# A change to a kernel

A Trainium2 kernel in Tile. Each change is traced through the code before it is run; then its result is given, and at the end why.

## The kernel

This version passes the check below.

~~~python
from contextlib import ExitStack
import concourse.bass as bass
import concourse.tile as tile
from concourse import mybir
from concourse.bass import ts
from concourse.masks import make_identity, make_upper_triangular
from concourse._compat import with_exitstack
F32 = mybir.dt.float32
U32 = mybir.dt.uint32
AF = mybir.ActivationFunctionType
ALU = mybir.AluOpType
AX = mybir.AxisListType
@with_exitstack
def kernel_body(
    ctx: ExitStack,
    tc: tile.TileContext,
    x: bass.AP,
    Wq: bass.AP,
    Wk: bass.AP,
    Wv: bass.AP,
    Wb: bass.AP,
    conv_q_w: bass.AP,
    conv_k_w: bass.AP,
    conv_v_w: bass.AP,
    rms_w: bass.AP,
    Wo: bass.AP,
    gate_w: bass.AP,
    w1: bass.AP,
    w2: bass.AP,
    w3: bass.AP,
    out: bass.AP,
):
    nc = tc.nc
    P = 128
    B, L, DM = x.shape
    KC = DM // P
    E, _, FH = w1.shape
    H = Wb.shape[1]
    D = DM // H
    NP = H // 2
    KW = conv_q_w.shape[2]
    NT = 4
    TB = NT * P
    NBLK = L // TB
    EG = 512 // FH
    EPS = 1e-5
    const = ctx.enter_context(tc.tile_pool(name="const", bufs=1))
    blk = ctx.enter_context(tc.tile_pool(name="blk", bufs=2))
    wk = ctx.enter_context(tc.tile_pool(name="wk", bufs=2))
    sm = ctx.enter_context(tc.tile_pool(name="sm", bufs=4))
    ps = ctx.enter_context(tc.tile_pool(name="ps", bufs=2, space=bass.MemoryType.PSUM))
    xv = x.rearrange("b (n t p) d -> b n p t d", p=P, t=NT)
    ov = out.rearrange("b (n t p) d -> b n p t d", p=P, t=NT)
    gate_sb = const.tile([P, KC, E], F32, name="gate_sb")
    nc.scalar.dma_start(gate_sb, gate_w.rearrange("(kc p) e -> p kc e", p=P))
    w1_sb = const.tile([P, KC, E, FH], F32, name="w1_sb")
    w3_sb = const.tile([P, KC, E, FH], F32, name="w3_sb")
    w2_sb = const.tile([P, E, DM], F32, name="w2_sb")
    for kc in range(KC):
        nc.scalar.dma_start(w1_sb[:, kc], w1[:, ts(kc, P), :].rearrange("e p f -> p e f"))
        nc.gpsimd.dma_start(w3_sb[:, kc], w3[:, ts(kc, P), :].rearrange("e p f -> p e f"))
    nc.scalar.dma_start(w2_sb, w2.rearrange("e f d -> f e d"))
    wp_sb = const.tile([P, 3, KC, DM], F32, name="wp_sb")
    cw_sb = const.tile([P, 3 * KC, KW], F32, name="cw_sb")
    for i, (w, cw) in enumerate(((Wk, conv_k_w), (Wq, conv_q_w), (Wv, conv_v_w))):
        nc.scalar.dma_start(wp_sb[:, i], w.rearrange("(kc p) m -> p kc m", p=P))
        nc.scalar.dma_start(
            cw_sb[:, i * KC : (i + 1) * KC, :], cw.rearrange("(kc p) o j -> p kc (o j)", p=P)
        )
    wb_sb = const.tile([P, KC, H], F32, name="wb_sb")
    nc.scalar.dma_start(wb_sb, Wb.rearrange("(kc p) h -> p kc h", p=P))
    wo_sb = const.tile([P, KC, DM], F32, name="wo_sb")
    nc.scalar.dma_start(wo_sb, Wo.rearrange("(kc p) m -> p kc m", p=P))
    rw_sb = const.tile([P, 1], F32, name="rw_sb")
    for i in range(P // D):
        nc.scalar.dma_start(rw_sb[ts(i, D), :], rms_w.rearrange("(d o) -> d o", o=1))
    nc.vector.tensor_scalar_mul(wo_sb, wo_sb, rw_sb)
    ident = const.tile([P, P], F32, name="ident")
    make_identity(nc, ident)
    causal = const.tile([P, P], F32, name="causal")
    make_upper_triangular(nc, causal, val=1.0, diag=True)
    low1 = const.tile([P, P // 2, 2], F32, name="low1")
    nc.gpsimd.memset(low1, 0.0)
    nc.gpsimd.affine_select(
        out=low1.rearrange("p a b -> p (a b)"),
        in_=low1.rearrange("p a b -> p (a b)"),
        compare_op=ALU.not_equal,
        fill=-1.0,
        base=-1,
        pattern=[[-1, P]],
        channel_multiplier=1,
    )
    nc.gpsimd.memset(low1[:, :, 1:2], 0.0)
    low1 = low1.rearrange("p a b -> p (a b)")
    up = {}
    m = 2
    while m < P:
        nb = P // (2 * m)
        u = const.tile([P, nb, 2, m], F32, name=f"up{m}")
        nc.gpsimd.memset(u, 1.0)
        uf = u.rearrange("p a b c -> p (a b c)")
        for base, sign in ((0, 1), (m - 1, -1)):
            nc.gpsimd.affine_select(
                out=uf,
                in_=uf,
                compare_op=ALU.is_ge,
                fill=0.0,
                base=base,
                pattern=[[-sign * 2 * m, nb], [0, 2 * m]],
                channel_multiplier=sign,
            )
        nc.gpsimd.memset(u[:, :, 0, :], 0.0)
        up[m] = uf
        m *= 2
    ones2 = const.tile([P, 2], F32, name="ones2")
    nc.gpsimd.memset(ones2, 0.0)
    for i in range(2):
        nc.gpsimd.memset(ones2[ts(i, D), i : i + 1], 1.0)
    iota_e = const.tile([P, E], F32, name="iota_e")
    nc.gpsimd.iota(
        iota_e,
        pattern=[[1, E]],
        base=0,
        channel_multiplier=0,
        allow_small_or_imprecise_dtypes=True,
    )
    euler = const.tile([P, 1], F32, name="euler")
    nc.gpsimd.memset(euler, 2.718281828459045)
    reuler = const.tile([P, 1], F32, name="reuler")
    nc.gpsimd.memset(reuler, 0.36787944117144233)
    mhalf = const.tile([P, 1], F32, name="mhalf")
    nc.gpsimd.memset(mhalf, -0.5)
    khalf = const.tile([P, 2, H], F32, name="khalf")
    nc.gpsimd.memset(khalf[:, 0, :], 0.5)
    nc.gpsimd.memset(khalf[:, 1, :], -0.5)
    S, carry = [], []
    kz = const.tile([P, H, TB], F32, name="kz")
    nc.gpsimd.memset(kz, 0.0)
    for b in range(B):
        s_b = const.tile([P, NP, P], F32, name=f"S_{b}")
        nc.gpsimd.memset(s_b, 0.0)
        S.append(s_b)
        c_b = sm.tile([P, 3 * KC, KW - 1], F32, tag="carry", name=f"carry_{b}")
        nc.gpsimd.memset(c_b, 0.0)
        carry.append(c_b)
    def mm(o, lhsT, rhs, start=True, stop=True):
        nc.tensor.matmul(o, lhsT=lhsT, rhs=rhs, start=start, stop=stop)
    def layernorm_T(xt, u):
        st = sm.tile([P, NT, 6], F32, tag="st", name=f"st_{u}")
        mv = sm.tile([P, NT, 2], F32, tag="mv", name=f"mv_{u}")
        for t in range(NT):
            nc.vector.bn_stats(st[:, t, :], xt[:, t, :])
        for t in range(NT):
            nc.vector.bn_aggr(mv[:, t, :], st[:, t, :])
        ve = sm.tile([P, NT], F32, tag="ve", name=f"ve_{u}")
        nc.vector.tensor_scalar_add(ve, mv[:, :, 1], EPS)
        rs = sm.tile([P, NT], F32, tag="rs", name=f"rs_{u}")
        nc.gpsimd.tensor_tensor(rs, ve, mhalf.to_broadcast([P, NT]), ALU.pow)
        xn = blk.tile([P, NT, DM], F32, tag="xn", name=f"xn_{u}")
        for t in range(NT):
            nc.vector.tensor_scalar(
                xn[:, t, :], xt[:, t, :], mv[:, t, 0:1], rs[:, t : t + 1], ALU.subtract, ALU.mult
            )
        return transposed(xn, "xT", u, 3)
    def transposed(a, tag, u, bufs):
        aT = blk.tile([P, KC, TB], F32, tag=tag, name=f"{tag}_{u}", bufs=bufs)
        for kc in range(KC):
            pt = ps.tile([P, TB], F32, tag="tr", name=f"pt{tag}_{u}_{kc}")
            for t in range(NT):
                nc.tensor.transpose(pt[:, ts(t, P)], a[:, t, ts(kc, P)], ident)
            if kc % 2 == 0:
                nc.scalar.copy(aT[:, kc, :], pt)
            else:
                nc.vector.tensor_copy(aT[:, kc, :], pt)
        return aT
    def ffn(xt, dst, u):
        xT = layernorm_T(xt, u)
        yield 1.0
        plg = ps.tile([P, NT, E], F32, tag="y", name=f"plg_{u}")
        for t in range(NT):
            for kc in range(KC):
                mm(plg[:, t, :], xT[:, kc, ts(t, P)], gate_sb[:, kc, :], kc == 0, kc == KC - 1)
        mx = sm.tile([P, NT], F32, tag="mx", name=f"mx_{u}")
        nc.vector.tensor_reduce(mx, plg, AX.X, ALU.max)
        lx = sm.tile([P, NT, E], F32, tag="lx", name=f"lx_{u}")
        nc.vector.tensor_tensor(
            lx, plg, mx.unsqueeze(2).to_broadcast([P, NT, E]), ALU.subtract
        )
        ex = sm.tile([P, NT, E], F32, tag="ex", name=f"ex_{u}")
        nc.gpsimd.tensor_tensor(
            ex.rearrange("p t e -> p (t e)"),
            euler.to_broadcast([P, NT * E]),
            lx.rearrange("p t e -> p (t e)"),
            ALU.pow,
        )
        se = sm.tile([P, NT], F32, tag="se", name=f"se_{u}")
        nc.vector.tensor_reduce(se, ex, AX.X, ALU.add)
        rse = sm.tile([P, NT], F32, tag="rse", name=f"rse_{u}")
        nc.vector.reciprocal(rse, se)
        m8 = sm.tile([P, NT, 8], F32, tag="m8", name=f"m8_{u}")
        i8 = sm.tile([P, NT, 8], U32, tag="i8", name=f"i8_{u}")
        for t in range(NT):
            nc.vector.max(m8[:, t, :], ex[:, t, :])
            nc.vector.max_index(i8[:, t, :], m8[:, t, :], ex[:, t, :])
        i2 = sm.tile([P, NT, 2], F32, tag="i2", name=f"i2_{u}")
        nc.vector.tensor_copy(i2, i8[:, :, 0:2])
        pk = sm.tile([P, NT, 2, E], F32, tag="pk", name=f"pk_{u}")
        nc.vector.tensor_tensor(
            pk,
            iota_e.unsqueeze(1).unsqueeze(1).to_broadcast([P, NT, 2, E]),
            i2.unsqueeze(3).to_broadcast([P, NT, 2, E]),
            ALU.is_equal,
        )
        sc = sm.tile([P, NT, E], F32, tag="sc", name=f"sc_{u}")
        nc.vector.tensor_tensor(sc, pk[:, :, 0, :], pk[:, :, 1, :], ALU.add)
        nc.vector.tensor_tensor(sc, sc, ex, ALU.mult)
        nc.vector.tensor_tensor(sc, sc, rse.unsqueeze(2).to_broadcast([P, NT, E]), ALU.mult)
        yield 1.0
        for t in range(NT):
            py = ps.tile([P, DM], F32, tag="y", name=f"py_{u}_{t}")
            for g in range(E // EG):
                p1 = ps.tile([P, EG, FH], F32, tag="fa", name=f"p1_{u}_{t}_{g}")
                p3 = ps.tile([P, EG, FH], F32, tag="fa", name=f"p3_{u}_{t}_{g}")
                for pp, ww in ((p1, w1_sb), (p3, w3_sb)):
                    for kc in range(KC):
                        mm(pp, xT[:, kc, ts(t, P)], ww[:, kc, ts(g, EG), :], kc == 0, kc == KC - 1)
                hs = wk.tile([P, EG, FH], F32, tag="hs", name=f"hs_{u}_{t}_{g}")
                hh = wk.tile([P, EG, FH], F32, tag="hh", name=f"hh_{u}_{t}_{g}")
                for j in range(EG):
                    e = g * EG + j
                    s_e = sc[:, t, e : e + 1]
                    nc.scalar.activation(hs[:, j, :], p1[:, j, :], AF.Silu, scale=s_e)
                    nc.vector.scalar_tensor_tensor(
                        hh[:, j, :], p3[:, j, :], s_e, hs[:, j, :], ALU.mult, ALU.mult
                    )
                pt = ps.tile([FH, EG, P], F32, tag="tr", name=f"ph_{u}_{t}_{g}")
                for j in range(EG):
                    nc.tensor.transpose(pt[:, j, :], hh[:, j, :], ident)
                hT = wk.tile([FH, EG, P], F32, tag="hT", name=f"hT_{u}_{t}_{g}")
                if g % 2 == 0:
                    nc.scalar.copy(hT, pt)
                else:
                    nc.vector.tensor_copy(hT, pt)
                for j in range(EG):
                    e = g * EG + j
                    mm(py, hT[:, j, :], w2_sb[:, e, :], e == 0, e == E - 1)
                yield 5.3
            nc.vector.scalar_tensor_tensor(
                dst[:, t, :], py, 0.5, xt[:, t, :], ALU.mult, ALU.add
            )
    def attention(b, xt, dst, u):
        xT = layernorm_T(xt, u)
        yield 1.0
        pb = ps.tile([P, NT, H], F32, tag="y", name=f"pb_{u}")
        for t in range(NT):
            for kc in range(KC):
                mm(pb[:, t, :], xT[:, kc, ts(t, P)], wb_sb[:, kc, :], kc == 0, kc == KC - 1)
        bl = sm.tile([P, NT * H], F32, tag="bl", name=f"bl_{u}")
        nc.vector.tensor_copy(bl, pb.rearrange("p t h -> p (t h)"))
        eb = sm.tile([P, NT, H], F32, tag="eb", name=f"eb_{u}")
        nc.gpsimd.tensor_tensor(
            eb.rearrange("p t h -> p (t h)"), reuler.to_broadcast([P, NT * H]), bl, ALU.pow
        )
        yield 1.0
        kq = blk.tile([P, NP, 2, TB], F32, tag="kq", name=f"kq_{u}")
        vT = blk.tile([P, NP, TB], F32, tag="vT", name=f"vT_{u}", bufs=1)
        sq = blk.tile([P, NP, 2, TB], F32, tag="sqr", name=f"sqr_{u}", bufs=1)
        c_old = carry[b]
        c_new = sm.tile([P, 3 * KC, KW - 1], F32, tag="carry", name=f"carry_{u}")
        carry[b] = c_new
        for i in range(3):
            for pr in range(NP):
                c = i * NP + pr
                pj = ps.tile([P, TB], F32, tag="fa", name=f"pj_{u}_{c}")
                for kc in range(KC):
                    mm(pj, wp_sb[:, i, kc, ts(pr, P)], xT[:, kc, :], kc == 0, kc == KC - 1)
                pre = wk.tile([P, KW - 1 + TB], F32, tag="pre", name=f"pre_{u}_{c}")
                nc.gpsimd.tensor_copy(pre[:, 0 : KW - 1], c_old[:, c, :])
                nc.scalar.copy(pre[:, KW - 1 :], pj)
                nc.gpsimd.tensor_copy(c_new[:, c, :], pre[:, TB:])
                cv = wk.tile([P, TB], F32, tag="cv", name=f"cv_{u}_{c}")
                nc.scalar.activation(cv, pj, AF.Copy, scale=cw_sb[:, c, KW - 1 : KW])
                for j in range(KW - 1):
                    nc.vector.scalar_tensor_tensor(
                        cv, pre[:, j : j + TB], cw_sb[:, c, j : j + 1], cv, ALU.mult, ALU.add
                    )
                if i == 2:
                    nc.scalar.activation(vT[:, pr, :], cv, AF.Silu)
                else:
                    y = kq[:, pr, i, :]
                    nc.scalar.activation(y, cv, AF.Silu)
                    nc.gpsimd.tensor_tensor(sq[:, pr, i, :], y, y, ALU.mult)
                if i == 0:
                    for j in range(2):
                        nc.gpsimd.tensor_copy(
                            kz[ts(j, D), 2 * pr + j, :], kq[ts(j, D), pr, 0, :]
                        )
                yield 1.7
        pn = ps.tile([P, NT, 2, H], F32, tag="y", name=f"pn_{u}")
        for t in range(NT):
            for i in range(2):
                for pr in range(NP):
                    mm(pn[:, t, i, ts(pr, 2)], sq[:, pr, i, ts(t, P)], ones2)
        ns = sm.tile([P, NT, 2, H], F32, tag="ns", name=f"ns_{u}")
        nc.vector.tensor_copy(ns[:, :, 0, :], pn[:, :, 0, :])
        nc.vector.tensor_scalar_mul(ns[:, :, 1, :], pn[:, :, 1, :], float(D))
        nr = sm.tile([P, NT, 2 * H], F32, tag="nr", name=f"nr_{u}")
        nc.gpsimd.tensor_tensor(
            nr,
            ns.rearrange("p t i h -> p t (i h)"),
            khalf.rearrange("p i h -> p (i h)").unsqueeze(1).to_broadcast([P, NT, 2 * H]),
            ALU.pow,
        )
        gk = sm.tile([P, NT, H], F32, tag="gk", name=f"gk_{u}")
        nc.vector.scalar_tensor_tensor(gk, eb, 1.0, ns[:, :, 0, :], ALU.add, ALU.mult)
        nc.vector.reciprocal(gk, gk)
        yield 2.0
        o1 = blk.tile([P, NT, H, D], F32, tag="o1", name=f"o1_{u}")
        def inverse(t):
            v = f"{u}_{t}"
            pt = ps.tile([P, 2, NP, P], F32, tag="tr", name=f"pkv_{v}")
            for pr in range(NP):
                nc.tensor.transpose(pt[:, 0, pr, :], kq[:, pr, 0, ts(t, P)], ident)
                nc.tensor.transpose(pt[:, 1, pr, :], vT[:, pr, ts(t, P)], ident)
            kt = wk.tile([P, NP, P], F32, tag="kt", name=f"kt_{v}")
            nc.scalar.copy(kt, pt[:, 0])
            vn = wk.tile([P, H, D], F32, tag="vn", name=f"vn_{v}")
            nc.vector.tensor_tensor(
                vn,
                pt[:, 1].rearrange("p r (j d) -> p (r j) d", d=D),
                nr[:, t, 0:H].unsqueeze(2).to_broadcast([P, H, D]),
                ALU.mult,
            )
            gs = wk.tile([P, H, P], F32, tag="gs", name=f"gs_{v}")
            at = wk.tile([P, H, P], F32, tag="at", name=f"at_{v}")
            for pr in range(NP):
                pg = ps.tile([P, 2, 2, P], F32, tag="at", name=f"pg_{v}_{pr}")
                for j in range(2):
                    mm(pg[:, j], kz[:, 2 * pr + j, ts(t, P)], kq[:, pr, :, ts(t, P)])
                for j in range(2):
                    h = 2 * pr + j
                    nc.scalar.activation(
                        gs[:, h, :], pg[:, j, 0, :], AF.Copy, scale=gk[:, t, h : h + 1]
                    )
                nc.vector.tensor_tensor(
                    at[:, ts(pr, 2), :],
                    pg[:, :, 1, :],
                    causal.unsqueeze(1).to_broadcast([P, 2, P]),
                    ALU.mult,
                )
            T = wk.tile([P, H, P], F32, tag="T", name=f"T1_{v}")
            nc.gpsimd.tensor_tensor(
                T, gs, low1.unsqueeze(1).to_broadcast([P, H, P]), ALU.mult
            )
            nc.gpsimd.tensor_tensor(
                T, T, ident.unsqueeze(1).to_broadcast([P, H, P]), ALU.add
            )
            ptt = ps.tile([P, H, P], F32, tag="at", name=f"ptt_{v}")
            for h in range(H):
                nc.tensor.transpose(ptt[:, h, :], T[:, h, :], ident)
            TT = wk.tile([P, H, P], F32, tag="TT", name=f"TT1_{v}")
            nc.scalar.copy(TT, ptt)
            yield 2.6
            m = 2
            while m < P:
                pp = ps.tile([P, H, P], F32, tag="at", name=f"pp_{v}_{m}")
                for h in range(H):
                    mm(pp[:, h, :], gs[:, h, :], TT[:, h, :])
                pm = wk.tile([P, H, P], F32, tag="pm", name=f"pm_{v}_{m}")
                nc.vector.tensor_tensor(
                    pm, pp, up[m].unsqueeze(1).to_broadcast([P, H, P]), ALU.mult
                )
                if 2 * m < P:
                    px = ps.tile([P, H, P], F32, tag="at", name=f"px_{v}_{m}")
                    for h in range(H):
                        mm(px[:, h, :], pm[:, h, :], T[:, h, :])
                pxt = ps.tile([P, H, P], F32, tag="at", name=f"pxt_{v}_{m}")
                for h in range(H):
                    mm(pxt[:, h, :], T[:, h, :], pm[:, h, :])
                if 2 * m < P:
                    T2 = wk.tile([P, H, P], F32, tag="T", name=f"T{m}_{v}")
                    nc.vector.tensor_tensor(T2, T, px, ALU.subtract)
                    T = T2
                TT2 = wk.tile([P, H, P], F32, tag="TT", name=f"TT{m}_{v}")
                nc.vector.tensor_tensor(TT2, TT, pxt, ALU.subtract)
                TT = TT2
                m *= 2
                yield 2.5
            tg = wk.tile([P, H, P], F32, tag="tg", name=f"tg_{v}")
            nc.gpsimd.tensor_tensor(
                tg, TT, gk[:, t, :].unsqueeze(2).to_broadcast([P, H, P]), ALU.mult
            )
            return kt, vn, at, tg
        def advance(t, kt, vn, at, tg):
            v = f"{u}_{t}"
            s_b = S[b]
            pks = ps.tile([P, NP, P], F32, tag="y", name=f"pks_{v}")
            for pr in range(NP):
                mm(pks[:, pr, :], kq[:, pr, 0, ts(t, P)], s_b[:, pr, :])
            r = wk.tile([P, H, D], F32, tag="r", name=f"r_{v}")
            nc.vector.tensor_tensor(
                r, vn, pks.rearrange("p r (j d) -> p (r j) d", d=D), ALU.subtract
            )
            pmid = ps.tile([P, H, D], F32, tag="y", name=f"pmid_{v}")
            for h in range(H):
                mm(pmid[:, h, :], tg[:, h, :], r[:, h, :])
            mid = wk.tile([P, H, D], F32, tag="mid", name=f"mid_{v}")
            nc.vector.tensor_copy(mid, pmid)
            po = ps.tile([P, H, D], F32, tag="y", name=f"po_{v}")
            for pr in range(NP):
                mm(
                    po[:, ts(pr, 2), :].rearrange("p j d -> p (j d)"),
                    kq[:, pr, 1, ts(t, P)],
                    s_b[:, pr, :],
                    True,
                    False,
                )
                for j in range(2):
                    h = 2 * pr + j
                    mm(po[:, h, :], at[:, h, :], mid[:, h, :], False, j == 1)
            nc.vector.tensor_tensor(
                o1[:, t], po, nr[:, t, H:].unsqueeze(2).to_broadcast([P, H, D]), ALU.mult
            )
            pds = ps.tile([P, NP, P], F32, tag="y", name=f"pds_{v}")
            for pr in range(NP):
                mm(
                    pds[:, pr, :],
                    kt[:, pr, :],
                    mid[:, ts(pr, 2), :].rearrange("p j d -> p (j d)"),
                )
            for j in range(2):
                s_j = s_b[ts(j, D), :, ts(j, D)]
                nc.vector.tensor_tensor(s_j, s_j, pds[ts(j, D), :, ts(j, D)], ALU.add)
        ready = None
        for t in range(NT):
            made = yield from inverse(t)
            if ready is not None:
                advance(*ready)
                yield 2.1
            ready = (t, *made)
        advance(*ready)
        yield 2.1
        osq = blk.tile([P, NT * H, D], F32, tag="osq", name=f"osq_{u}", bufs=1)
        of = o1.rearrange("p t h d -> p (t h) d")
        nc.gpsimd.tensor_tensor(osq, of, of, ALU.mult)
        ms = sm.tile([P, NT * H], F32, tag="ms", name=f"ms_{u}")
        nc.vector.tensor_reduce(ms, osq, AX.X, ALU.add)
        nc.vector.tensor_scalar(ms, ms, 1.0 / D, EPS, ALU.mult, ALU.add)
        rr = sm.tile([P, NT * H], F32, tag="rr", name=f"rr_{u}")
        nc.gpsimd.tensor_tensor(rr, ms, mhalf.to_broadcast([P, NT * H]), ALU.pow)
        on = blk.tile([P, NT, DM], F32, tag="osq", name=f"on_{u}", bufs=1)
        nc.gpsimd.tensor_tensor(
            on.rearrange("p t (h d) -> p (t h) d", d=D),
            of,
            rr.unsqueeze(2).to_broadcast([P, NT * H, D]),
            ALU.mult,
        )
        oT = transposed(on, "oT", u, 1)
        for t in range(NT):
            py = ps.tile([P, DM], F32, tag="y", name=f"pw_{u}_{t}")
            for kc in range(KC):
                mm(py, oT[:, kc, ts(t, P)], wo_sb[:, kc, :], kc == 0, kc == KC - 1)
            nc.vector.tensor_tensor(dst[:, t, :], xt[:, t, :], py, ALU.add)
        yield 4.0
    items = [(b, n) for n in range(NBLK) for b in range(B)]
    x0, x1, x2 = {}, {}, {}
    def load(s):
        if s < len(items):
            b, n = items[s]
            x0[s] = blk.tile([P, NT, DM], F32, tag="x0", name=f"x0_{s}", bufs=2)
            nc.sync.dma_start(x0[s], xv[b, n])
    def ffns(s):
        if s >= 2:
            i = s - 2
            b, n = items[i]
            res = blk.tile([P, NT, DM], F32, tag="res", name=f"res_{i}", bufs=1)
            yield from ffn(x2.pop(i), res, f"b{i}")
            nc.sync.dma_start(ov[b, n], res)
        if s < len(items):
            x1[s] = blk.tile([P, NT, DM], F32, tag="x1", name=f"x1_{s}", bufs=2)
            yield from ffn(x0.pop(s), x1[s], f"a{s}")
    def attn(s):
        i = s - 1
        if 0 <= i < len(items):
            x2[i] = blk.tile([P, NT, DM], F32, tag="x2", name=f"x2_{i}", bufs=2)
            yield from attention(items[i][0], x1.pop(i), x2[i], f"c{i}")
    load(0)
    for s in range(len(items) + 2):
        load(s + 1)
        todo = [[0.0, attn(s)], [0.0, ffns(s)]]
        while todo:
            k = min(range(len(todo)), key=lambda k: todo[k][0])
            try:
                todo[k][0] += next(todo[k][1])
            except StopIteration:
                del todo[k]
_INS = [
    "L0_attn_x",
    "L0_attn_Wq",
    "L0_attn_Wk",
    "L0_attn_Wv",
    "L0_attn_Wb",
    "L0_attn_conv_q_w",
    "L0_attn_conv_k_w",
    "L0_attn_conv_v_w",
    "L0_attn_rms_w",
    "L0_attn_Wo",
    "L0_ffn_gate_w",
    "L0_ffn_w1",
    "L0_ffn_w2",
    "L0_ffn_w3",
]
_OUTS = [((2, 4096, 256), "float32")]
def kernel(**inputs):
    import numpy as _np
    import concourse.bacc as _bacc
    import concourse.tile as _tile
    from concourse import mybir as _mybir
    from concourse.bass_utils import run_bass_kernel_spmd as _run
    nc = _bacc.Bacc("TRN2", target_bir_lowering=False, num_devices=1)
    arrays, args = {}, []
    for name in _INS:
        a = _np.ascontiguousarray(inputs[name])
        arrays[f"in_{name}_dram"] = a
        args.append(
            nc.dram_tensor(
                f"in_{name}_dram", a.shape, _mybir.dt.from_np(a.dtype), kind="ExternalInput"
            ).ap()
        )
    for i, (shape, dtype) in enumerate(_OUTS):
        dt = _mybir.dt.from_np(_np.dtype(dtype))
        args.append(nc.dram_tensor(f"out_{i}_dram", shape, dt, kind="ExternalOutput").ap())
    with _tile.TileContext(nc) as tc:
        kernel_body(tc, *args)
    r = _run(nc, [arrays], core_ids=[0])
    got = tuple(r.results[0][f"out_{i}_dram"] for i in range(len(_OUTS)))
    return got[0]
~~~

## The check

Each version is built for the chip and then run in the instruction-level simulator with its race detector on. The run must end, and the outputs must be finite and agree with the reference within bounds. A version can fail by a data race, a semaphore race, a deadlock, NaN or inf, wrong values, a read of memory that it has not written, or a refusal by the build. The simulator fills memory that was never written with NaN and refuses most reads of bytes that still belong to an earlier tile. Tile gives a tile its slot at its first write; tiles of one tag take their slots in the order in which the code first writes them, while other ready work may be reordered; a deadlock over slots is found when the kernel is built. The race detector takes semaphore waits and drains, with what follows from them, as order. Queue order serves between TensorE's matmuls and transposes, except in the row-tile case below; on another engine it does not order a compute instruction's write after an earlier compute instruction's read, whatever the distance. It also counts as data races, when nothing orders them, two engines on one PSUM bank and 32-partition quadrant, reads included; two matmuls from different row tiles of one tiling mode into one bank and quadrant; and two Pool instructions in which different Q7 cores both read or both write the same 16 partitions, the cores being counted from each operand's start partition. A wait on an engine's compute instruction covers its earlier compute instructions. Most reads of SBUF or PSUM bytes last written under another tensor's name are refused, padding included.

## Change 1, to the kernel above

~~~diff
--- before.py
+++ after.py
@@ -6,6 +6,7 @@
 from concourse.masks import make_identity, make_upper_triangular
 from concourse._compat import with_exitstack
 F32 = mybir.dt.float32
+I32 = mybir.dt.int32
 U32 = mybir.dt.uint32
 AF = mybir.ActivationFunctionType
 ALU = mybir.AluOpType
@@ -42,24 +43,30 @@
     NT = 4
     TB = NT * P
     NBLK = L // TB
-    EG = 512 // FH
     EPS = 1e-5
+    GB = 4
+    GT = GB * NT
+    NTL = (2 * GT * P + E * (P - 1)) // P
+    NTL += NTL % 2
     const = ctx.enter_context(tc.tile_pool(name="const", bufs=1))
     blk = ctx.enter_context(tc.tile_pool(name="blk", bufs=2))
     wk = ctx.enter_context(tc.tile_pool(name="wk", bufs=2))
     sm = ctx.enter_context(tc.tile_pool(name="sm", bufs=4))
     ps = ctx.enter_context(tc.tile_pool(name="ps", bufs=2, space=bass.MemoryType.PSUM))
+    dram = ctx.enter_context(tc.tile_pool(name="dram", bufs=1, space=bass.MemoryType.DRAM))
     xv = x.rearrange("b (n t p) d -> b n p t d", p=P, t=NT)
     ov = out.rearrange("b (n t p) d -> b n p t d", p=P, t=NT)
     gate_sb = const.tile([P, KC, E], F32, name="gate_sb")
     nc.scalar.dma_start(gate_sb, gate_w.rearrange("(kc p) e -> p kc e", p=P))
-    w1_sb = const.tile([P, KC, E, FH], F32, name="w1_sb")
-    w3_sb = const.tile([P, KC, E, FH], F32, name="w3_sb")
-    w2_sb = const.tile([P, E, DM], F32, name="w2_sb")
-    for kc in range(KC):
-        nc.scalar.dma_start(w1_sb[:, kc], w1[:, ts(kc, P), :].rearrange("e p f -> p e f"))
-        nc.gpsimd.dma_start(w3_sb[:, kc], w3[:, ts(kc, P), :].rearrange("e p f -> p e f"))
-    nc.scalar.dma_start(w2_sb, w2.rearrange("e f d -> f e d"))
+    WROW = 2 * KC * FH + DM
+    wcat = dram.tile([E * P, WROW], F32, name="wcat")
+    wv = wcat.rearrange("(e p) c -> p e c", p=P)
+    for i, w in enumerate((w1, w3)):
+        for kc in range(KC):
+            nc.scalar.dma_start(
+                wv[:, :, ts(i * KC + kc, FH)], w[:, ts(kc, P), :].rearrange("e p f -> p e f")
+            )
+    nc.scalar.dma_start(wv[:, :, 2 * KC * FH :], w2.rearrange("e f d -> f e d"))
     wp_sb = const.tile([P, 3, KC, DM], F32, name="wp_sb")
     cw_sb = const.tile([P, 3 * KC, KW], F32, name="cw_sb")
     for i, (w, cw) in enumerate(((Wk, conv_k_w), (Wq, conv_q_w), (Wv, conv_v_w))):
@@ -117,13 +124,20 @@
     for i in range(2):
         nc.gpsimd.memset(ones2[ts(i, D), i : i + 1], 1.0)
     iota_e = const.tile([P, E], F32, name="iota_e")
-    nc.gpsimd.iota(
-        iota_e,
-        pattern=[[1, E]],
-        base=0,
-        channel_multiplier=0,
-        allow_small_or_imprecise_dtypes=True,
-    )
+    iota_t = const.tile([P, NTL], F32, name="iota_t")
+    iota_k = const.tile([P, GT], F32, name="iota_k")
+    for tl, step in ((iota_e, 1), (iota_t, 1), (iota_k, P)):
+        nc.gpsimd.iota(
+            tl,
+            pattern=[[step, tl.shape[1]]],
+            base=0,
+            channel_multiplier=0,
+            allow_small_or_imprecise_dtypes=True,
+        )
+    before = const.tile([P, P], F32, name="before")
+    make_upper_triangular(nc, before, val=1.0, diag=False)
+    ones = const.tile([P, P], F32, name="ones")
+    nc.gpsimd.memset(ones, 1.0)
     euler = const.tile([P, 1], F32, name="euler")
     nc.gpsimd.memset(euler, 2.718281828459045)
     reuler = const.tile([P, 1], F32, name="reuler")
@@ -143,6 +157,16 @@
         c_b = sm.tile([P, 3 * KC, KW - 1], F32, tag="carry", name=f"carry_{b}")
         nc.gpsimd.memset(c_b, 0.0)
         carry.append(c_b)
+    slots = [dram.tile([NTL * P, DM], F32, name=f"slots_{i}") for i in range(2)]
+    made = [dram.tile([NTL * P, DM], F32, name=f"made_{i}") for i in range(2)]
+    zero = const.tile([P, DM], F32, name="zero")
+    nc.vector.memset(zero, 0.0)
+    for s in slots:
+        for i in range(NTL // 4):
+            nc.sync.dma_start(
+                s[ts(i, 4 * P), :].rearrange("(p r) d -> p r d", p=P),
+                zero.unsqueeze(1).to_broadcast([P, 4, DM]),
+            )
     def mm(o, lhsT, rhs, start=True, stop=True):
         nc.tensor.matmul(o, lhsT=lhsT, rhs=rhs, start=start, stop=stop)
     def layernorm_T(xt, u):
@@ -161,9 +185,9 @@
             nc.vector.tensor_scalar(
                 xn[:, t, :], xt[:, t, :], mv[:, t, 0:1], rs[:, t : t + 1], ALU.subtract, ALU.mult
             )
-        return transposed(xn, "xT", u, 3)
+        return mv, rs, transposed(xn, "xT", u, 3)
     def transposed(a, tag, u, bufs):
-        aT = blk.tile([P, KC, TB], F32, tag=tag, name=f"{tag}_{u}", bufs=bufs)
+        aT = blk.tile([P, KC, TB], F32, tag="xn", name=f"xn_{u}")
         for kc in range(KC):
             pt = ps.tile([P, TB], F32, tag="tr", name=f"pt{tag}_{u}_{kc}")
             for t in range(NT):
@@ -173,9 +197,8 @@
             else:
                 nc.vector.tensor_copy(aT[:, kc, :], pt)
         return aT
-    def ffn(xt, dst, u):
-        xT = layernorm_T(xt, u)
-        yield 1.0
+    def route(xt, i, pk, mk, u):
+        mv, rs, xT = layernorm_T(xt, u)
         plg = ps.tile([P, NT, E], F32, tag="y", name=f"plg_{u}")
         for t in range(NT):
             for kc in range(KC):
@@ -204,52 +227,165 @@
             nc.vector.max_index(i8[:, t, :], m8[:, t, :], ex[:, t, :])
         i2 = sm.tile([P, NT, 2], F32, tag="i2", name=f"i2_{u}")
         nc.vector.tensor_copy(i2, i8[:, :, 0:2])
-        pk = sm.tile([P, NT, 2, E], F32, tag="pk", name=f"pk_{u}")
         nc.vector.tensor_tensor(
-            pk,
+            pk[:, ts(i, NT)],
             iota_e.unsqueeze(1).unsqueeze(1).to_broadcast([P, NT, 2, E]),
             i2.unsqueeze(3).to_broadcast([P, NT, 2, E]),
             ALU.is_equal,
         )
-        sc = sm.tile([P, NT, E], F32, tag="sc", name=f"sc_{u}")
-        nc.vector.tensor_tensor(sc, pk[:, :, 0, :], pk[:, :, 1, :], ALU.add)
-        nc.vector.tensor_tensor(sc, sc, ex, ALU.mult)
-        nc.vector.tensor_tensor(sc, sc, rse.unsqueeze(2).to_broadcast([P, NT, E]), ALU.mult)
-        yield 1.0
-        for t in range(NT):
-            py = ps.tile([P, DM], F32, tag="y", name=f"py_{u}_{t}")
-            for g in range(E // EG):
-                p1 = ps.tile([P, EG, FH], F32, tag="fa", name=f"p1_{u}_{t}_{g}")
-                p3 = ps.tile([P, EG, FH], F32, tag="fa", name=f"p3_{u}_{t}_{g}")
-                for pp, ww in ((p1, w1_sb), (p3, w3_sb)):
+        nc.vector.tensor_tensor(
+            mk[:, ts(i, NT), :], pk[:, ts(i, NT), 0, :], pk[:, ts(i, NT), 1, :], ALU.add
+        )
+        sc = sm.tile([P, NT, 2], F32, tag="sc", name=f"sc_{u}", bufs=GB + 1)
+        nc.vector.tensor_tensor(
+            sc, m8[:, :, 0:2], rse.unsqueeze(2).to_broadcast([P, NT, 2]), ALU.mult
+        )
+        nc.vector.tensor_tensor(sc, sc, rs.unsqueeze(2).to_broadcast([P, NT, 2]), ALU.mult)
+        bi = sm.tile([P, NT, 2], F32, tag="bi", name=f"bi_{u}", bufs=GB + 1)
+        nc.vector.scalar_tensor_tensor(
+            bi, sc, -1.0, mv[:, :, 0:1].to_broadcast([P, NT, 2]), ALU.mult, ALU.mult
+        )
+        return sc, bi
+    def place(pk, mk, u):
+        run = sm.tile([P, GT + 1, E], F32, tag="run", name=f"run_{u}", bufs=2)
+        nc.vector.memset(run[:, 0, :], 0.0)
+        for t in range(GT):
+            nc.vector.tensor_tensor(run[:, t + 1, :], run[:, t, :], mk[:, t, :], ALU.add)
+        pr = ps.tile([P, GT + 1, E], F32, tag="y", name=f"pr_{u}")
+        prf = pr.rearrange("p t e -> p (t e)")
+        mm(prf, before, mk.rearrange("p t e -> p (t e)"), True, False)
+        mm(prf, ones, run.rearrange("p t e -> p (t e)"), False, True)
+        over = sm.tile([P, E, GT], F32, tag="over", name=f"over_{u}", bufs=1)
+        nc.vector.tensor_tensor(
+            over,
+            pr[:, GT, :].unsqueeze(2).to_broadcast([P, E, GT]),
+            iota_k.unsqueeze(1).to_broadcast([P, E, GT]),
+            ALU.is_gt,
+        )
+        nt = sm.tile([P, E], F32, tag="nt", name=f"nt_{u}")
+        nc.vector.tensor_reduce(nt, over, AX.X, ALU.add)
+        end = sm.tile([P, E], F32, tag="end", name=f"end_{u}")
+        nc.vector.tensor_tensor_scan(end, ones[:, 0:E], nt, 0.0, ALU.mult, ALU.add)
+        ended = sm.tile([P, NTL, E], F32, tag="ended", name=f"ended_{u}", bufs=1)
+        nc.vector.tensor_tensor(
+            ended,
+            end.unsqueeze(1).to_broadcast([P, NTL, E]),
+            iota_t.unsqueeze(2).to_broadcast([P, NTL, E]),
+            ALU.is_le,
+        )
+        te = sm.tile([P, NTL], F32, tag="te", name=f"te_{u}", bufs=2)
+        nc.vector.tensor_reduce(te, ended, AX.X, ALU.add)
+        tei = sm.tile([P, NTL], I32, tag="tei", name=f"tei_{u}", bufs=2)
+        nc.vector.tensor_scalar_min(tei, te, float(E - 1))
+        base = sm.tile([P, E], F32, tag="base", name=f"base_{u}")
+        nc.vector.tensor_tensor(base, end, nt, ALU.subtract)
+        nc.vector.tensor_scalar_mul(base, base, float(P))
+        at = sm.tile([P, GT, E], F32, tag="atr", name=f"atr_{u}", bufs=2)
+        nc.vector.tensor_tensor(
+            at, pr[:, 0:GT, :], base.unsqueeze(1).to_broadcast([P, GT, E]), ALU.add
+        )
+        for k in range(2):
+            nc.vector.tensor_tensor(pk[:, :, k, :], pk[:, :, k, :], at, ALU.mult)
+        sl = sm.tile([P, GT, 2], F32, tag="sl", name=f"sl_{u}", bufs=2)
+        nc.vector.tensor_reduce(sl, pk, AX.X, ALU.add)
+        sli = sm.tile([P, GT, 2], I32, tag="sli", name=f"sli_{u}", bufs=3)
+        nc.vector.tensor_copy(sli, sl)
+        return sli, tei
+    def ffn(xs, par, u):
+        pk = sm.tile([P, GT, 2, E], F32, tag="pk", name=f"pk_{u}", bufs=1)
+        mk = sm.tile([P, GT + 1, E], F32, tag="mk", name=f"mk_{u}", bufs=2)
+        nc.vector.memset(mk[:, GT, :], 0.0)
+        rows = []
+        for i in range(GB):
+            rows.append(route(xs[i], i, pk, mk, f"{u}_{i}"))
+            yield 3.0
+        sli, tei = place(pk, mk, u)
+        put = []
+        for t in range(GT):
+            for k in range(2):
+                sc, bi = rows[t // NT]
+                row = wk.tile([P, DM], F32, tag="row", name=f"row_{u}_{t}_{k}", bufs=3)
+                nc.scalar.activation(
+                    row,
+                    xs[t // NT][:, t % NT, :],
+                    AF.Identity,
+                    scale=sc[:, t % NT, k : k + 1],
+                    bias=bi[:, t % NT, k : k + 1],
+                )
+                ins = nc.gpsimd.indirect_dma_start(
+                    out=slots[par],
+                    out_offset=bass.IndirectOffsetOnAxis(ap=sli[:, t, k : k + 1], axis=0),
+                    in_=row,
+                    in_offset=None,
+                )
+                for other in put:
+                    tc.declare_no_dep(ins.ins, other, reason="slots are disjoint")
+                put.append(ins.ins)
+        yield 2.0
+        for j in range(NTL // 2):
+            v = f"{u}_{j}"
+            we = []
+            for i in range(2):
+                r = nc.sync.value_load(
+                    tei[0:1, 2 * j + i : 2 * j + i + 1], min_val=0, max_val=E - 1
+                )
+                w_i = wk.tile([P, WROW], F32, tag="we", name=f"we_{v}_{i}", bufs=4)
+                nc.sync.dma_start(w_i, wcat[bass.ds(r * P, P), :])
+                we.append(w_i)
+            xi = wk.tile([P, 2, DM], F32, tag="xi", name=f"xi_{v}", bufs=2)
+            nc.sync.dma_start(
+                xi, slots[par][ts(j, 2 * P), :].rearrange("(i p) d -> p i d", p=P)
+            )
+            pt = ps.tile([P, 2, KC, P], F32, tag="tr", name=f"pxi_{v}")
+            for i in range(2):
+                for kc in range(KC):
+                    nc.tensor.transpose(pt[:, i, kc, :], xi[:, i, ts(kc, P)], ident)
+            xT = wk.tile([P, 2, KC, P], F32, tag="xiT", name=f"xiT_{v}")
+            if j % 2 == 0:
+                nc.scalar.copy(xT, pt)
+            else:
+                nc.vector.tensor_copy(xT, pt)
+            p13 = ps.tile([FH, 2, 2, P], F32, tag="fa", name=f"p13_{v}")
+            for w in range(2):
+                for i in range(2):
                     for kc in range(KC):
-                        mm(pp, xT[:, kc, ts(t, P)], ww[:, kc, ts(g, EG), :], kc == 0, kc == KC - 1)
-                hs = wk.tile([P, EG, FH], F32, tag="hs", name=f"hs_{u}_{t}_{g}")
-                hh = wk.tile([P, EG, FH], F32, tag="hh", name=f"hh_{u}_{t}_{g}")
-                for j in range(EG):
-                    e = g * EG + j
-                    s_e = sc[:, t, e : e + 1]
-                    nc.scalar.activation(hs[:, j, :], p1[:, j, :], AF.Silu, scale=s_e)
-                    nc.vector.scalar_tensor_tensor(
-                        hh[:, j, :], p3[:, j, :], s_e, hs[:, j, :], ALU.mult, ALU.mult
-                    )
-                pt = ps.tile([FH, EG, P], F32, tag="tr", name=f"ph_{u}_{t}_{g}")
-                for j in range(EG):
-                    nc.tensor.transpose(pt[:, j, :], hh[:, j, :], ident)
-                hT = wk.tile([FH, EG, P], F32, tag="hT", name=f"hT_{u}_{t}_{g}")
-                if g % 2 == 0:
-                    nc.scalar.copy(hT, pt)
-                else:
-                    nc.vector.tensor_copy(hT, pt)
-                for j in range(EG):
-                    e = g * EG + j
-                    mm(py, hT[:, j, :], w2_sb[:, e, :], e == 0, e == E - 1)
-                yield 5.3
-            nc.vector.scalar_tensor_tensor(
-                dst[:, t, :], py, 0.5, xt[:, t, :], ALU.mult, ALU.add
-            )
+                        mm(
+                            p13[:, w, i, :],
+                            we[i][:, ts(w * KC + kc, FH)],
+                            xT[:, i, kc, :],
+                            kc == 0,
+                            kc == KC - 1,
+                        )
+            hs = wk.tile([FH, 2, P], F32, tag="hs", name=f"hs_{v}")
+            nc.scalar.activation(hs, p13[:, 0], AF.Silu)
+            nc.vector.tensor_tensor(hs, p13[:, 1], hs, ALU.mult)
+            py = ps.tile([P, 2, DM], F32, tag="y", name=f"py_{v}")
+            for i in range(2):
+                mm(py[:, i, :], hs[:, i, :], we[i][:, 2 * KC * FH :])
+            yo = wk.tile([P, 2, DM], F32, tag="yo", name=f"yo_{v}")
+            if j % 2 == 0:
+                nc.vector.tensor_copy(yo, py)
+            else:
+                nc.scalar.copy(yo, py)
+            nc.sync.dma_start(
+                made[par][ts(j, 2 * P), :].rearrange("(i p) d -> p i d", p=P), yo
+            )
+            yield 3.2
+        for t in range(GT):
+            xt = xs[t // NT][:, t % NT, :]
+            for k in range(2):
+                g = wk.tile([P, DM], F32, tag="got", name=f"got_{u}_{t}_{k}", bufs=3)
+                nc.gpsimd.indirect_dma_start(
+                    out=g,
+                    out_offset=None,
+                    in_=made[par],
+                    in_offset=bass.IndirectOffsetOnAxis(ap=sli[:, t, k : k + 1], axis=0),
+                )
+                nc.vector.scalar_tensor_tensor(xt, g, 0.5, xt, ALU.mult, ALU.add)
+            if t % NT == NT - 1:
+                yield 0.5
     def attention(b, xt, dst, u):
-        xT = layernorm_T(xt, u)
+        _, _, xT = layernorm_T(xt, u)
         yield 1.0
         pb = ps.tile([P, NT, H], F32, tag="y", name=f"pb_{u}")
         for t in range(NT):
@@ -315,7 +451,7 @@
         nc.vector.scalar_tensor_tensor(gk, eb, 1.0, ns[:, :, 0, :], ALU.add, ALU.mult)
         nc.vector.reciprocal(gk, gk)
         yield 2.0
-        o1 = blk.tile([P, NT, H, D], F32, tag="o1", name=f"o1_{u}")
+        o1 = blk.tile([P, NT, H, D], F32, tag="o1", name=f"o1_{u}", bufs=1)
         def inverse(t):
             v = f"{u}_{t}"
             pt = ps.tile([P, 2, NP, P], F32, tag="tr", name=f"pkv_{v}")
@@ -358,7 +494,7 @@
             ptt = ps.tile([P, H, P], F32, tag="at", name=f"ptt_{v}")
             for h in range(H):
                 nc.tensor.transpose(ptt[:, h, :], T[:, h, :], ident)
-            TT = wk.tile([P, H, P], F32, tag="TT", name=f"TT1_{v}")
+            TT = wk.tile([P, H, P], F32, tag="TT", name=f"TT1_{v}", bufs=3)
             nc.scalar.copy(TT, ptt)
             yield 2.6
             m = 2
@@ -381,12 +517,12 @@
                     T2 = wk.tile([P, H, P], F32, tag="T", name=f"T{m}_{v}")
                     nc.vector.tensor_tensor(T2, T, px, ALU.subtract)
                     T = T2
-                TT2 = wk.tile([P, H, P], F32, tag="TT", name=f"TT{m}_{v}")
+                TT2 = wk.tile([P, H, P], F32, tag="TT", name=f"TT{m}_{v}", bufs=3)
                 nc.vector.tensor_tensor(TT2, TT, pxt, ALU.subtract)
                 TT = TT2
                 m *= 2
                 yield 2.5
-            tg = wk.tile([P, H, P], F32, tag="tg", name=f"tg_{v}")
+            tg = wk.tile([P, H, P], F32, tag="TT", name=f"tg_{v}", bufs=3)
             nc.gpsimd.tensor_tensor(
                 tg, TT, gk[:, t, :].unsqueeze(2).to_broadcast([P, H, P]), ALU.mult
             )
@@ -440,7 +576,7 @@
             ready = (t, *made)
         advance(*ready)
         yield 2.1
-        osq = blk.tile([P, NT * H, D], F32, tag="osq", name=f"osq_{u}", bufs=1)
+        osq = blk.tile([P, NT * H, D], F32, tag="sqr", name=f"osq_{u}", bufs=1)
         of = o1.rearrange("p t h d -> p (t h) d")
         nc.gpsimd.tensor_tensor(osq, of, of, ALU.mult)
         ms = sm.tile([P, NT * H], F32, tag="ms", name=f"ms_{u}")
@@ -448,14 +584,14 @@
         nc.vector.tensor_scalar(ms, ms, 1.0 / D, EPS, ALU.mult, ALU.add)
         rr = sm.tile([P, NT * H], F32, tag="rr", name=f"rr_{u}")
         nc.gpsimd.tensor_tensor(rr, ms, mhalf.to_broadcast([P, NT * H]), ALU.pow)
-        on = blk.tile([P, NT, DM], F32, tag="osq", name=f"on_{u}", bufs=1)
+        on = blk.tile([P, NT, DM], F32, tag="sqr", name=f"on_{u}", bufs=1)
         nc.gpsimd.tensor_tensor(
             on.rearrange("p t (h d) -> p (t h) d", d=D),
             of,
             rr.unsqueeze(2).to_broadcast([P, NT * H, D]),
             ALU.mult,
         )
-        oT = transposed(on, "oT", u, 1)
+        oT = transposed(on, "xT", f"o{u}", 3)
         for t in range(NT):
             py = ps.tile([P, DM], F32, tag="y", name=f"pw_{u}_{t}")
             for kc in range(KC):
@@ -463,35 +599,44 @@
             nc.vector.tensor_tensor(dst[:, t, :], xt[:, t, :], py, ALU.add)
         yield 4.0
     items = [(b, n) for n in range(NBLK) for b in range(B)]
-    x0, x1, x2 = {}, {}, {}
-    def load(s):
-        if s < len(items):
-            b, n = items[s]
-            x0[s] = blk.tile([P, NT, DM], F32, tag="x0", name=f"x0_{s}", bufs=2)
-            nc.sync.dma_start(x0[s], xv[b, n])
+    NG = len(items) // GB
+    xg = {}
+    def load(g):
+        if g < NG:
+            xg[g] = []
+            for i in range(GB):
+                b, n = items[g * GB + i]
+                x_b = blk.tile([P, NT, DM], F32, tag="x", name=f"x_{g}_{i}", bufs=3 * GB)
+                nc.sync.dma_start(x_b, xv[b, n])
+                xg[g].append(x_b)
     def ffns(s):
+        if s < NG:
+            yield from ffn(xg[s], s % 2, f"a{s}")
         if s >= 2:
-            i = s - 2
-            b, n = items[i]
-            res = blk.tile([P, NT, DM], F32, tag="res", name=f"res_{i}", bufs=1)
-            yield from ffn(x2.pop(i), res, f"b{i}")
-            nc.sync.dma_start(ov[b, n], res)
-        if s < len(items):
-            x1[s] = blk.tile([P, NT, DM], F32, tag="x1", name=f"x1_{s}", bufs=2)
-            yield from ffn(x0.pop(s), x1[s], f"a{s}")
+            g = s - 2
+            yield from ffn(xg[g], s % 2, f"b{g}")
+            for i in range(GB):
+                b, n = items[g * GB + i]
+                nc.sync.dma_start(ov[b, n], xg[g][i])
+            del xg[g]
     def attn(s):
-        i = s - 1
-        if 0 <= i < len(items):
-            x2[i] = blk.tile([P, NT, DM], F32, tag="x2", name=f"x2_{i}", bufs=2)
-            yield from attention(items[i][0], x1.pop(i), x2[i], f"c{i}")
-    load(0)
-    for s in range(len(items) + 2):
-        load(s + 1)
-        todo = [[0.0, attn(s)], [0.0, ffns(s)]]
+        g = s - 1
+        if 0 <= g < NG:
+            for i in range(GB):
+                x_b = xg[g][i]
+                yield from attention(items[g * GB + i][0], x_b, x_b, f"c{g}_{i}")
+    FFN_COST = 4 * 3.0 + 2.0 + NTL // 2 * 3.2 + 4 * 0.5
+    ATTN_COST = 96.0 * GB
+    for s in range(NG + 2):
+        load(s)
+        todo = [
+            [0.0, ATTN_COST, attn(s)],
+            [0.0, FFN_COST * ((s < NG) + (s >= 2)), ffns(s)],
+        ]
         while todo:
-            k = min(range(len(todo)), key=lambda k: todo[k][0])
+            k = min(range(len(todo)), key=lambda k: todo[k][0] / todo[k][1])
             try:
-                todo[k][0] += next(todo[k][1])
+                todo[k][0] += next(todo[k][2])
             except StopIteration:
                 del todo[k]
 _INS = [
~~~

### Trace

1. The hunks in order.
 - Header: `I32`, `GB`, `GT`, `NTL`; `EG` goes; a DRAM pool is added.
 - Expert weights move from SBUF into the DRAM tile `wcat`.
 - New constants `iota_t`, `iota_k`, `before`, `ones`, `zero`; DRAM `slots` and `made`, two each.
 - `transposed` ignores its `tag` and `bufs` and takes tag `"xn"`, name `xn_{u}`, pool default of 2.
 - `ffn` becomes `route`, `place`, scatter, per-tile expert work, gather.
 - `o1` drops to 1 buffer; `tg` joins `TT` with 3; `osq`/`on` join `sqr` with 1.
 - Driver: groups of 4 blocks, tag `x` with 12 buffers, updated in place.

2. Sizes. `ones2[ts(i, D)]` over two halves gives D=64; the PSUM tiles of 512 floats fit DM=256, so KC=2, H=4, NP=2. `w2_sb` puts f on 128 partitions, so FH=128. With L=4096 and B=2 there are 16 items, so NG=4. E is not printed; `nc.vector.max` returns 8 values per row. The old weights take 3·E KiB; at E=16 the passing kernel would exceed 208 KiB by a rough sum (24+48+92+52+5), so E=8 is the fit. Then NTL=(4096+1016)//128=39, made 40. `NTL // 4`=10 zero-fills cover 40 tiles exactly; E=16 would give 48, also whole.

3. SBUF space, in KiB. const is about 26 (kz 8, wp 6, wo 2, S 2, masks, zero). blk: xn 8, kq 16, vT 4, sqr 8, o1 4, x 48, making 88. wk: row 3, we 12, xi 4, xiT 4, hs 2, yo 4, got 3, pre 4, cv 4, kt 2, vn 2, gs 4, at 4, T 4, TT 6, pm 4, r 2, mid 2, making 70. sm is about 10 at E=8. The total of about 194 is below the 208 that the Trainium skill's SBUF page leaves usable. PSUM keeps four tags of two banks; `pr` is 17·8·4=544 bytes, `p13`, `py` and `pxi` are exactly 2 KiB.

4. Can `"xn"` with two slots deadlock? `layernorm_T` writes `xn`, then `transposed` writes `aT` under the same tag. The long holder is attention's `aT_c`, which lives over several yields until the six projections end. At s=1: attention writes xn_c in slot 0 and aT_c in slot 1, yields; xn_c is released. Then `route` writes xn_a in slot 0. aT_a's first copy finds both slots taken. Could attention's later code free aT_c? `pb` shares tag `y` and follows `plg`, which needs aT_a, so that path is closed.

5. The other way out is to free xn_a before aT_a is written. Its readers are only `nc.tensor.transpose(pt[:, ts(t, P)], a[:, t, ts(kc, P)], ident)` for kc=0 and 1. Each kc writes its own `pt` of tag `tr`, which has two banks. The kc=1 transposes do not depend on the kc=0 copy, so both banks fill, xn_a's last reader is done, slot 0 is freed, and aT_a takes it. The earlier `tr` tile in the second bank is evacuated by code already issued. Tile permits this reordering since slots are bound at the first write and the tag order xn_a, aT_a is kept.

6. Can two long holders meet? `route` does not yield between `xn` and the gate matmuls, so the ffn stream holds nothing across a yield. Attention holds one: `aT_c` until the projections, and later `oT`, read by Wo matmuls before the next yield. Only one attention runs at a time. A middle trip, route i=1 during projections: aT_c in one slot, xn then aT cycling through the other. The deadlock question closes on KC=2 equalling the two `tr` banks. The duplicated name `xn_{u}` on two tiles stays a doubt about the builder; no printed line refuses it.

7. `TT` with 3: tg_t lives until `advance(t)`, called after `inverse(t+1)`. During that inverse the chain needs TT and TT2, which with tg_t makes 3. At tg_{t+1}: tg_t, last TT, the new one, 3. `sqr`: sq is done at `pn`, osq at the reduce before `rr`, then `on`. `o1` is read by `on` before the next attention's first write. These fit.

8. `x` with 12: at s=2 groups 0, 1, 2 are live. `load(3)` waits on group 0's output DMAs, issued at s=2. In-place updates read and write the same elements.

9. Routing arithmetic. `before` is strictly upper, so its product counts earlier partitions; `ones` with `run` adds earlier tiles; row GT is the total because `mk[:, GT, :]` is zeroed. `over` counts k·128 below the total, a ceiling, at most 16 for 2048 tokens. The scan gives `end`; `ended` counts experts finished before each tile; `min(E-1)` bounds unused tiles. `base` is the start times 128. Slots are distinct integers below 5120, exact in fp32.

10. Values. Row = sc·rs·x − sc·rs·mean is the score times the normalised row, equal to the old scaling of both p1 and p3 inputs. `we[i][:, ts(w * KC + kc, FH)]` matches the `wcat` columns; K is the model chunk, M is f. Gathering twice with 0.5 gives the old residual. p13 groups in one bank run one after another, so a later clear meets only completed sums, under the PSUM rule in the Trainium skill.

11. First reads. `slots` is zeroed over all rows; later padding holds old finite rows. All NTL//2=20 trips write `made`, covering 40 tiles before gathering. `run` row 0 and rows 1 to 16 are written. `wcat` is filled through both weight loops and w2.

12. Races. `declare_no_dep` lets scatters of one group overlap; step 9 makes their rows disjoint. How history is kept for the later readers of `slots` is builder behaviour not printed. PSUM readers: p13 is read by ScalarE, then VectorE through `hs`, a true dependence. `pr` has only VectorE readers; Pool touches no PSUM operand.

13. Operand legality: indirect DMAs go from GpSimd, 4-byte types only, one PSUM input per VectorE operation. `value_load` bounds match `tei`; the int32 conversion is of exact integers.

14. Weighing: arithmetic, space and first writes hold. The riskiest new access is the first write of `aT` in tag `xn`, closed by the two `tr` banks that let `xn` be released first. Residual doubts are the repeated name and the undeclared scatter order. The forecast is a pass, with a slot deadlock as the next likeliest result.

Verdict before the run: it passes the check (chance of passing: 60 in 100).

### Result

The version passed the check. It also gave the right result on a Trainium2 chip.

## Why change 1 passed

A near version was refused by the build:

~~~text
ValueError: Not enough space for pool "sm" with 14.53125 kb per partition, max_allocated=0 in MemoryType.SB. There was 0.65625 kb per partition left
  Pool allocated at kernel.py:54
  line 670, in kernel: kernel_body(tc, *args)
~~~

From that version to this one (the hunks that bear on the fault; one other is left out):

~~~diff
--- before.py
+++ after.py
@@ -170,5 +170,5 @@
     def mm(o, lhsT, rhs, start=True, stop=True):
         nc.tensor.matmul(o, lhsT=lhsT, rhs=rhs, start=start, stop=stop)
-    def layernorm_T(xt, u, tag="xn", bufs=1):
+    def layernorm_T(xt, u):
         st = sm.tile([P, NT, 6], F32, tag="st", name=f"st_{u}")
         mv = sm.tile([P, NT, 2], F32, tag="mv", name=f"mv_{u}")
@@ -181,12 +181,12 @@
         rs = sm.tile([P, NT], F32, tag="rs", name=f"rs_{u}")
         nc.gpsimd.tensor_tensor(rs, ve, mhalf.to_broadcast([P, NT]), ALU.pow)
-        xn = blk.tile([P, NT, DM], F32, tag=tag, name=f"{tag}_{u}", bufs=bufs)
+        xn = blk.tile([P, NT, DM], F32, tag="xn", name=f"xn_{u}")
         for t in range(NT):
             nc.vector.tensor_scalar(
                 xn[:, t, :], xt[:, t, :], mv[:, t, 0:1], rs[:, t : t + 1], ALU.subtract, ALU.mult
             )
-        return xn, transposed(xn, "xT", u, 3)
+        return mv, rs, transposed(xn, "xT", u, 3)
     def transposed(a, tag, u, bufs):
-        aT = blk.tile([P, KC, TB], F32, tag=tag, name=f"{tag}_{u}", bufs=bufs)
+        aT = blk.tile([P, KC, TB], F32, tag="xn", name=f"xn_{u}")
         for kc in range(KC):
             pt = ps.tile([P, TB], F32, tag="tr", name=f"pt{tag}_{u}_{kc}")
@@ -199,5 +199,5 @@
         return aT
     def route(xt, i, pk, mk, u):
-        xn, xT = layernorm_T(xt, u, "xr", GB)
+        mv, rs, xT = layernorm_T(xt, u)
         plg = ps.tile([P, NT, E], F32, tag="y", name=f"plg_{u}")
         for t in range(NT):
@@ -241,5 +241,10 @@
             sc, m8[:, :, 0:2], rse.unsqueeze(2).to_broadcast([P, NT, 2]), ALU.mult
         )
-        return xn, sc
+        nc.vector.tensor_tensor(sc, sc, rs.unsqueeze(2).to_broadcast([P, NT, 2]), ALU.mult)
+        bi = sm.tile([P, NT, 2], F32, tag="bi", name=f"bi_{u}", bufs=GB + 1)
+        nc.vector.scalar_tensor_tensor(
+            bi, sc, -1.0, mv[:, :, 0:1].to_broadcast([P, NT, 2]), ALU.mult, ALU.mult
+        )
+        return sc, bi
     def place(pk, mk, u):
         run = sm.tile([P, GT + 1, E], F32, tag="run", name=f"run_{u}", bufs=2)
@@ -288,5 +293,5 @@
         return sli, tei
     def ffn(xs, par, u):
-        pk = sm.tile([P, GT, 2, E], F32, tag="pk", name=f"pk_{u}", bufs=2)
+        pk = sm.tile([P, GT, 2, E], F32, tag="pk", name=f"pk_{u}", bufs=1)
         mk = sm.tile([P, GT + 1, E], F32, tag="mk", name=f"mk_{u}", bufs=2)
         nc.vector.memset(mk[:, GT, :], 0.0)
@@ -299,8 +304,12 @@
         for t in range(GT):
             for k in range(2):
-                xn, sc = rows[t // NT]
+                sc, bi = rows[t // NT]
                 row = wk.tile([P, DM], F32, tag="row", name=f"row_{u}_{t}_{k}", bufs=3)
                 nc.scalar.activation(
-                    row, xn[:, t % NT, :], AF.Copy, scale=sc[:, t % NT, k : k + 1]
+                    row,
+                    xs[t // NT][:, t % NT, :],
+                    AF.Identity,
+                    scale=sc[:, t % NT, k : k + 1],
+                    bias=bi[:, t % NT, k : k + 1],
                 )
                 ins = nc.gpsimd.indirect_dma_start(
~~~

The tightest place is SBUF. The rule comes from the message and the SBUF page of the Trainium skill: the pools must fit about 208 KiB per partition.

The near version kept every routed `xn` until its scatter, under tag "xr" with `GB` = 4 buffers. With "xn" at 1 and "xT" at 3, that is 8 tiles of 4 KiB, 32 KiB. Pool "sm" needed 14.53125 KiB and found 0.65625, so 13.875 KiB were missing.

This version writes both `xn` and `aT` under tag "xn" with two slots, 8 KiB, and frees 24 KiB. `row` is instead recomputed from `xs[t // NT][:, t % NT, :]` with `scale` and `bias`, so no normalised block outlives its transposes. `bi` adds 5 × 32 = 160 bytes; `pk` at one buffer saves 1024. "sm" becomes 14016 bytes, 13.6875 KiB, which leaves about 11 KiB.

Two slots suffice because the slot of `xn` can be reused once its transposes finish: its two `pt` tiles fill the two "tr" banks without waiting for `aT`. Attention may hold one slot for its `aT` across yields, while `route` cycles the other.

The trace in hindsight. Steps 3 to 6 decided it: space, then the two-slot tag. Step 3 is false in "sm is about 10 at E=8": padding each tile to 32 bytes, the tags sum to 14016 bytes, 13.6875 KiB. Its "const is about 26" counts to about 25. Its "total of about 194" becomes about 197 (25 + 88 + 70 + 13.7), still below 208. Step 1 overstates one point: `transposed` still uses `tag` in the name of `pt`, and only the tile `aT` ignores it. The same count for the near version gives 14880 bytes, exactly the message's 14.53125 KiB, which supports E=8, the value step 2 inferred because E is not printed. The build settles the repeated name `xn_{u}` (step 6); the checked run, with its race detector on, settles the scatter order (step 12), which rested on unprinted builder behaviour.

To carry over. When a change recomputes a value to avoid keeping its tile, recount the pools in bytes with padding, and check that the merged tag's slots can be freed before the next first write under that tag needs one.
